# A change to a kernel

A Trainium2 kernel in raw Bass for eight cores. Each change is traced through the code before it is run; then its result is given, and at the end why.

## The inputs

From the reference program:

~~~python
kernel_name = 'mk_flamingo_gated_d1_seqx_r4_00dab9'
~~~

The reference program's inputs, by name, type and shape, before any split over the cores:

~~~text
x: float32 [4, 512, 512]
ctx_512: float32 [4, 512, 128]
g_xattn: float32 [1]
g_ffn: float32 [1]
L0_xattn_Wq: float32 [512, 512]
L0_xattn_Wkv_expand: float32 [1024, 128]
L0_xattn_Wout: float32 [512, 512]
L0_ffn_w_gating: float32 [2, 512, 2048]
L0_ffn_w_linear: float32 [2048, 512]
~~~

## The kernel

This version passes the check below. Parts that the changes do not touch are left out, as marked.

~~~python
from contextlib import ExitStack
import concourse.bass as bass
from concourse import mybir
F32 = mybir.dt.float32
F16 = mybir.dt.float16
BF16 = mybir.dt.bfloat16
FP8 = mybir.dt.float8e4
U16 = mybir.dt.uint16
I32 = mybir.dt.int32
ALU = mybir.AluOpType
ACT = mybir.ActivationFunctionType
AX = mybir.AxisListType
CORES = 8
P = 128
HEADS = 4
HD = P // HEADS
HALF = P // 2
ROWS = 3
EPS = 1e-5
MASKED = -1.0e30
DUMMY = 1.0e4
A_SCALE = 2.0**-8
BITS_MAGIC = 1.5 * 2.0**30
LEAST_BINADE = 1.5 * 2.0**-6
TO_THREE_BITS = 2.0**20
HIGHEST_BITS = 0x4040
def flamingo_core(nc, x, ctxT, key_weight, g_xattn, g_ffn, wqT, wkvT, woT, w_gating, w_linear, out):
    T, D = x.shape
    L, S = ctxT.shape
    F = w_linear.shape[0]
    TT, KT, KD, GROUPS, FT = T // P, S // P, D // P, D // P, F // P
    SCALE = float(HD) ** -0.5
    assert L == P and T == 256 and S == 2 * T and D == 512 and F == 2048
    MAX_UNITS = [(0, 1), (1, 0), (0, 0), (0, 2), (0, 3), (1, 2), (1, 1), (1, 3)]
    PAIR_SLOTS = [0, 1, 2, 0, 1, 2, 0, 1, 2, 0, 1, 2, 0, 1, 0, 1]
    HEAD_PAIRS = [(0, 1), (2, 3)]
    NEG_BATCHES = [(slice(0, 5), 4), (slice(5, 8), 7)]
    UNITS = [(0, (0, 1)), (0, (2, 3)), (1, (0, )), (1, (1, )), (1, (2, )), (1, (3, ))]
    KEY_COLUMNS = [[(1, HALF, slice(0, HALF)), (0, 0, slice(HALF, HALF + P))],
                   [(3, HALF, slice(0, HALF)), (2, 0, slice(HALF, HALF + P)), (1, 0, slice(HALF + P, HALF + 2 * P)),
                    (0, 0, slice(HALF + 2 * P, HALF + 3 * P))]]
    WIDTHS = [HALF + P, 3 * P + HALF]
    ADDED = (2, 3, 4)
    WIDTH = 1024
    SLICES, PARTS = F // WIDTH, 6
    CHUNKS = SLICES * PARTS
    CHUNK = 2 * WIDTH
    LANDED = [16 * (1 + (c % PARTS < 4)) for c in range(CHUNKS)]
    QUERIES = [(1, slice(0, P)), (0, slice(0, T)), (2, slice(0, T)), (3, slice(0, T)), (1, slice(P, T))]
    HALF_D = D // 2
    PIECE = CHUNK // 2
    PIECES = 2 * CHUNKS
    DVE_PIECES = (8, 9, 10, 11)
    ACT_PIECES = [n for n in range(PIECES) if n not in DVE_PIECES]
    WARM_UP, KEEP_WARM = 9, 8
    PAIRS = FT // 2
    SPLIT, LAST = 5, PAIRS - 1
    STEPS = ([(jp, tt, 1) for tt in range(TT) for jp in range(SPLIT)] + [(jp, 0, TT) for jp in range(SPLIT, LAST)]
             + [(LAST, tt, 1) for tt in range(TT)])
    OUT_PARTS = [(tt, c, c + D // 2) for tt in range(TT) for c in (0, D // 2)]
    OUTS = len(OUT_PARTS)
    SLICE_PAIRS = PAIRS // SLICES
    with ExitStack() as stack:
        def sb(name, shape, dt):
            return stack.enter_context(nc.sbuf_tensor(name, shape, dt))
        def sem(name):
            return stack.enter_context(nc.semaphore(name))
        wq = sb("wq", [P, KD, D], F32)
        wkv = sb("wkv", [P, 2 * D], F32)
        wk, wv = wkv[:, 0:D], wkv[:, D:2 * D]
        wo = sb("wo", [P, KD, D], F32)
        w_raw = sb("w_raw", [P, CHUNKS, CHUNK], F32)
        w_up = sb("w_up", [P, SLICES, 2, KD, WIDTH], FP8)
        w_down = sb("w_down", [P, FT, D], FP8)
        x_res = sb("x_res", [P, TT, D], F32)
        normed = sb("normed", [P, TT, D], F32)
        hT = sb("hT", [P, KD, T], F32)
        ctx = sb("ctx", [P, S], F32)
        kT = sb("kT", [P, GROUPS, S], F32)
# ... lines 80 to 87 left out
        attT = sb("attT", [P, GROUPS, T], F32)
        h2T = sb("h2T", [P, KD, T], FP8)
        ident = sb("ident", [P, P], F32)
        ident_bf = sb("ident_bf", [P, P], BF16)
# ... lines 92 to 109 left out
        out_tile = values[:, 0:TT, :]
        probs = [[probs0, wq[:, 0:3, :].rearrange("p k o -> p (k o)").rearrange("p (h n c) -> p h n c", h=HEADS, n=2)],
                 probs1]
        normed_8 = hT[:, 0, :].bitcast(FP8).rearrange("p (i d) -> p i d", i=TT)
        added = [hT[:, 2:4, :].rearrange("p k t -> p (k t)").rearrange("p (h t) -> p h t", h=HEADS),
                 normed[:, 0, :].rearrange("p (h t) -> p h t", h=HEADS)]
        inverse = normed[:, 1, :].rearrange("p (i t) -> p i t", i=2)
        seen_bits = ctx[:, :].bitcast(I32)
        binades = kT[:, 0:2, :].rearrange("p g s -> p (g s)").bitcast(BF16)
        quad_a = stack.enter_context(nc.psum_tensor("quad_a", [P, HEADS, 512], F32))
        quad_b = stack.enter_context(nc.psum_tensor("quad_b", [P, HEADS, 512], F32))
        ps_keys = [quad_a[:, g, :] for g in range(GROUPS)]
        ps_hT = [[quad_b[:, 0, 0:T], quad_b[:, 1, 0:T]], [quad_a[:, 0, 0:T], quad_a[:, 0, T:2 * T]]]
        ps_max = [quad_a[:, 0:2, :], quad_a[:, 2:4, :], quad_b[:, 0:2, :]]
        ps_small = quad_b[:, 2, :]
        ps_queries = [quad_b[:, b, :] for b in (3, 2, 2, 3, 3)]
        ps_values = [quad_b[:, b, :] for b in (3, 2, 2, 3)]
        ps_neg = [quad_b[:, 2, :], quad_a[:, 3, :]]
        ps_scores = quad_b
        ps_att = [quad_a[:, 0, :], quad_a[:, 1, :]]
        ps_out = [quad_a[:, 2, :], quad_a[:, 3, :]]
        ps_h2T = ps_out
        ps_y = ps_att
        ps_bits = quad_a[:, 2, 0:1]
        const_step, consts_ready = sem("const_step"), sem("consts_ready")
        small_in, small_ps, weights_ready, gates_ready, dummy_ready = (
            sem(n) for n in ("small_in", "small_ps", "weights_ready", "gates_ready", "dummy_ready"))
        x_in = [sem(f"x_in{i}") for i in range(TT)]
        ctx_in, wk_landed, wv_landed, wq_first, wo_landed = (
            sem(n) for n in ("ctx_in", "wk_landed", "wv_landed", "wq_first", "wo_landed"))
        wq_second = sem("wq_second")
        chunk_in = [sem(f"chunk_in{c}") for c in range(CHUNKS)]
        conv_dve, conv_act = sem("conv_dve"), sem("conv_act")
        ln1_stats, ln1_rstd, h1_ready = sem("ln1_stats"), sem("ln1_rstd"), sem("h1_ready")
        ln2_stats, ln2_rstd, h2_ready = sem("ln2_stats"), sem("ln2_rstd"), sem("h2_ready")
        hT_copied = sem("hT_copied")
        h1T_ps, hT_ready, h2T_ps, h2T_ready = (sem(n) for n in ("h1T_ps", "hT_ready", "h2T_ps", "h2T_ready"))
        k_ps, k_ready, q_ps, q_ready, v_ps, v_ready = (
            sem(n) for n in ("k_ps", "k_ready", "q_ps", "q_ready", "v_ps", "v_ready"))
        max_ps, max_ready, neg_step, neg_ps, neg_ready = (
            sem(n) for n in ("max_ps", "max_ready", "neg_step", "neg_ps", "neg_ready"))
        scores_ps, exp_ready, tri_ready, pv_done = (
            sem(n) for n in ("scores_ps", "exp_ready", "tri_ready", "pv_done"))
        add_step, added_ready = sem("add_step"), sem("added_ready")
        inverse_ready, att_ready = sem("inverse_ready"), sem("att_ready")
        proj_ps, x2_ready = sem("proj_ps"), sem("x2_ready")
        up_ps, gelu_ready, act_step, act_ready = (sem(n) for n in ("up_ps", "gelu_ready", "act_step", "act_ready"))
        y_ps, y_ready, out_ready, out_stored = sem("y_ps"), sem("y_ready"), sem("out_ready"), sem("out_stored")
        bits_joined, bits_folded, bits_ready, bits_ps, finite_known = (
            sem(n) for n in ("bits_joined", "bits_folded", "bits_ready", "bits_ps", "finite_known"))
        binade_step, piece_sum, pieces_rounded = sem("binade_step"), sem("piece_sum"), sem("pieces_rounded")
        general_gate_ps, general_ff1_ps, general_gelu, general_step, general_act = (
            sem(n) for n in ("general_gate_ps", "general_ff1_ps", "general_gelu", "general_step", "general_act"))
        general_y_ps, general_y, general_out, general_stored = (
            sem(n) for n in ("general_y_ps", "general_y", "general_out", "general_stored"))
        block = stack.enter_context(nc.Block())
        def chunk_home(c):
            m, part = c // PARTS, c % PARTS
            if part < 4:
                return w_up[:, m, part // 2, part % 2 * 2:part % 2 * 2 + 2, :].rearrange("p k f -> p (k f)")
            j = KD * (2 * m + part - 4)
            return w_down[:, j:j + KD, :].rearrange("p j d -> p (j d)")
        def piece_home(n):
            return chunk_home(n // 2)[:, PIECE * (n % 2):PIECE * (n % 2) + PIECE]
        def piece_raw(n):
            return w_raw[:, n // 2, PIECE * (n % 2):PIECE * (n % 2) + PIECE]
        def wait_converted(queue, first, end):
            act_done = [n for n in ACT_PIECES if first <= n < end]
            dve_done = [n for n in DVE_PIECES if first <= n < end]
            if act_done:
                queue.wait_ge(conv_act, ACT_PIECES.index(act_done[-1]) + 1)
            if dve_done:
                queue.wait_ge(conv_dve, DVE_PIECES.index(dve_done[-1]) + 1)
        def rounded_bf(c, width):
            return w_raw[:, c, :].bitcast(BF16)[:, 1::2].rearrange("p (a b) -> p a b", b=width)
        def unit_places(i):
            tt, groups = UNITS[i]
            return tt, groups, probs[tt][i % 2]
        def step_places(n):
            jp, tt, tiles = STEPS[n]
            t = slice(P * tt, P * (tt + tiles))
            if tiles == 1:
                bank = quad_b[:, 2 * (jp % 2) + tt if jp == LAST else n % 4, :]
                both = bank.rearrange("p (i j t) -> p i j t", i=2, j=2)
            else:
                first = 2 * (jp % 2)
                both = quad_b[:, first:first + 2, :].rearrange("p i (j t) -> p i j t", j=2)
            return both[:, 0], both[:, 1], gelu[n % 2][:, :, t], aT[:, 2 * jp:2 * jp + 2, t]
        def free_after(n):
            jp, tt, tiles = STEPS[n]
            if jp < SPLIT:
                return max(n - 3, 0)
            pair = jp - SPLIT
            return 2 * SPLIT - 2 + 2 * pair if pair < 2 else 2 * SPLIT + pair - 1
        def unless_finite(queue, general_path):
            queue.wait_ge(finite_known, 1)
            finite = queue.value_load(all_finite[0:1, 0:1], min_val=0, max_val=1)
            with queue.If(finite == 0):
                general_path()
        @block.sync
        def _(sp):
            def load_chunk(c):
                m, part = c // PARTS, c % PARTS
                if part < 4:
                    k = part % 2 * 2 * P
                    dst = w_raw[:, c, :].rearrange("p (k f) -> p k f", k=2)
                    for f in (0, WIDTH // 2):
                        src = w_gating[part // 2, k:k + 2 * P, WIDTH * m + f:WIDTH * m + f + WIDTH // 2]
                        sp.dma_start(dst[:, :, f:f + WIDTH // 2], src.rearrange("(k p) f -> p k f", p=P)
                                     ).then_inc(chunk_in[c], 16)
                else:
                    j = D * (2 * m + part - 4)
                    sp.dma_start(w_raw[:, c, :].rearrange("p (j d) -> p j d", d=D),
                                 w_linear[j:j + D, :].rearrange("(j p) d -> p j d", p=P)).then_inc(chunk_in[c], 16)
            sp.dma_start(ctx[:, :], ctxT).then_inc(ctx_in, 16)
            sp.dma_start(wk, wkvT[:, 0:D]).then_inc(wk_landed, 16)
            sp.dma_start(x_res[:, 0, :], x[0:P, :]).then_inc(x_in[0], 16)
            sp.dma_start(x_res[:, 1, :], x[P:2 * P, :]).then_inc(x_in[1], 16)
            sp.dma_start(small[:, 0:P], key_weight.rearrange("p o -> o p")).then_inc(small_in, 16)
            for i, g_in in enumerate((g_xattn, g_ffn)):
                sp.dma_start(small[:, P + i:P + i + 1], g_in.rearrange("(o a) -> o a", o=1)).then_inc(small_in, 16)
            sp.dma_start(wv, wkvT[:, D:2 * D]).then_inc(wv_landed, 16)
            sp.dma_start(wq[:, :, 0:HALF_D], wqT[:, 0:HALF_D].rearrange("(k p) o -> p k o", p=P)).then_inc(wq_first, 16)
            sp.dma_start(wq[:, :, HALF_D:D], wqT[:, HALF_D:D].rearrange("(k p) o -> p k o", p=P)).then_inc(wq_second, 16)
            for c in range(CHUNKS):
                if c == 5:
                    sp.dma_start(wo[:, :, :], woT.rearrange("(k p) o -> p k o", p=P)).then_inc(wo_landed, 16)
                load_chunk(c)
            for i, (tt, c0, c1) in enumerate(OUT_PARTS):
                sp.wait_ge(out_ready, i + 1)
                sp.dma_start(out[P * tt:P * tt + P, c0:c1], out_tile[:, tt, c0:c1]).then_inc(out_stored, 16)
            def general_path():
                for tt in range(TT):
                    sp.wait_ge(general_out, tt + 1)
                    sp.dma_start(out[P * tt:P * tt + P, :], out_tile[:, tt, :]).then_inc(general_stored, 16)
                sp.wait_ge(general_stored, 16 * TT)
            unless_finite(sp, general_path)
            sp.wait_ge(out_stored, 16 * OUTS)
        @block.tensor
        def _(pe):
            def transpose_tile(tt):
                for i, dst in enumerate(ps_hT[tt]):
                    for k in (2 * i, 2 * i + 1):
                        last = nc.tensor.transpose(dst[:, P * (k % 2):P * (k % 2) + P], normed[:, tt, P * k:P * k + P],
                                                   ident[:, :])
                    last.then_inc(h1T_ps, 1)
            def turn(tt):
                pe.wait_ge(h2_ready, tt + 1)
                for k in range(KD):
                    last = nc.tensor.matmul(ps_h2T[tt][:, P * k:P * k + P], normed_8[:, tt, P * k:P * k + P],
                                            ident_8[:, :], start=True, stop=True)
                last.then_inc(h2T_ps, 1)
            def by_head(bank, weights, moving, first, final):
                for h in range(HEADS):
                    last = nc.tensor.matmul(bank[HD * h:HD * h + HD, :], weights[:, h::HEADS], moving, start=first,
                                            stop=final, tile_position=(0, HD * h), skip_group_check=True)
                return last
            def spread_small():
                nc.tensor.matmul(ps_small[:, 0:1], small[:, 0:P], ones[0:1, 0:1], start=True, stop=True)
                nc.tensor.matmul(ps_small[:, 1:3], ones[0:1, :], small[:, P:P + 2], start=True, stop=True
                                 ).then_inc(small_ps, 1)
            def project_keys(g):
                by_head(ps_keys[g], wk[:, P * g:P * g + P], ctx[:, :], True, True).then_inc(k_ps, 1)
            def project_queries(i):
                g, t = QUERIES[i]
                for k in range(KD):
                    last = by_head(ps_queries[i][:, 0:t.stop - t.start], wq[:, k, P * g:P * g + P], hT[:, k, t], k == 0,
                                   k == KD - 1)
                last.then_inc(q_ps, 1)
            def project_values(kt):
                nc.tensor.matmul(ps_values[kt], ctx[:, P * kt:P * kt + P], wv[:, :], start=True, stop=True
                                 ).then_inc(v_ps, 1)
            def max_pair(i):
                tt, g = MAX_UNITS[i // 2]
                before = [j for j in range(i) if PAIR_SLOTS[j] == PAIR_SLOTS[i]]
                if before:
                    pe.wait_ge(max_ready, before[-1] + 1)
                for h in HEAD_PAIRS[i % 2]:
                    rows = slice(HD * h, HD * h + HD)
                    last = nc.tensor.matmul(ps_max[PAIR_SLOTS[i]][:, h % 2, 0:2 * P * (tt + 1)],
                                            qT[rows, g, P * tt:P * tt + P], kT[rows, g, 0:2 * P * (tt + 1)],
                                            start=True, stop=True)
                last.then_inc(max_ps, 1)
            def max_unit(u):
                max_pair(2 * u)
                max_pair(2 * u + 1)
            def transpose_negated(batch):
                pe.wait_ge(neg_step, 4 * (batch + 1))
                dst, tiles = ps_neg[batch].bitcast(BF16), NEG_BATCHES[batch][0]
                for i, tile in enumerate(range(tiles.start, tiles.stop)):
                    last = nc.tensor.transpose(dst[:, P * i:P * i + P], neg[:, tile, :, :].rearrange("p h r -> p (h r)"),
                                               ident_bf[:, :])
                last.then_inc(neg_ps, 1)
            def scores_unit(i):
                if i > 0:
                    pe.wait_ge(exp_ready, 2 * i)
                tt, groups, _ = unit_places(i)
                first = True
                for n, g in enumerate(groups):
                    for kt, q, columns in KEY_COLUMNS[tt]:
                        dst = slice(WIDTHS[tt] * n + columns.start, WIDTHS[tt] * n + columns.stop)
                        for h in range(HEADS):
                            rows = slice(HD * h, HD * h + HD)
                            nc.tensor.matmul(ps_scores[:, h, dst], kT[rows, g, P * kt:P * kt + P],
                                             qT[rows, g, P * tt + q:P * tt + P], start=first, stop=False,
                                             skip_group_check=True)
                        first = False
                tiles = slice(GROUPS * tt + groups[0], GROUPS * tt + groups[0] + len(groups))
                for is_all in (False, True):
                    for h in range(HEADS):
                        rows = slice(HD * h, HD * h + ROWS)
                        dst = ps_scores[:, h, 0:WIDTHS[tt] * len(groups)].rearrange("p (n c) -> p n c", n=len(groups))
                        moving = negT[rows, tiles, 0 if is_all else HALF:P]
                        if not is_all:
                            dst = dst[:, :, 0:HALF]
                        elif tt == 0:
                            dst = dst[:, :, HALF:HALF + P]
                        else:
                            dst = dst[:, 0, HALF:HALF + 3 * P].rearrange("p (k t) -> p k t", k=3)
                            moving = moving.broadcast_to([ROWS, 3, P])
                        last = nc.tensor.matmul(dst, ones_bf[rows, :], moving, start=False, stop=True,
                                                skip_group_check=True, tile_position=(HD * h, 0))
                last.then_inc(scores_ps, 1)
            def values_unit(i):
                pe.wait_ge(tri_ready, i + 1)
                tt, groups, weights = unit_places(i)
                bank = ps_att[i % 2]
                for n, g in enumerate(groups):
                    tiles = sorted(KEY_COLUMNS[tt])
                    for kt, q, columns in tiles:
                        for is_sum in (False, True):
                            if is_sum and i in ADDED:
                                continue
                            for h in range(HEADS):
                                c = P * g + HD * h
                                weight = ones[:, 0:HD] if is_sum else values[:, kt, c:c + HD]
                                dst = slice(T * is_sum + P * n + q, T * is_sum + P * n + P)
                                last = nc.tensor.matmul(bank[HD * h:HD * h + HD, dst], weight,
                                                        weights[:, h, n, columns],
                                                        start=(kt == 0 and not is_sum),
                                                        stop=(kt == tiles[-1][0]),
                                                        tile_position=(0, HD * h), skip_group_check=True)
                if i not in ADDED:
                    last.then_inc(pv_done, 1)
            def added_unit(i):
                pe.wait_ge(added_ready, ADDED.index(i) + 1)
                for h in range(HEADS):
                    last = nc.tensor.matmul(ps_att[i % 2][HD * h:HD * h + HD, T:T + P], ones[:, 0:HD],
                                            added[i % 2][:, h, :], start=False, stop=True,
                                            tile_position=(0, HD * h), skip_group_check=True)
                last.then_inc(pv_done, 1)
            def project_out(g, tt):
                last = nc.tensor.matmul(ps_out[tt], attT[:, g, P * tt:P * tt + P], wo[:, g, :], start=(g == 0),
                                        stop=(g == GROUPS - 1))
                if g == GROUPS - 1:
                    last.then_inc(proj_ps, 1)
            def up(n):
# ... lines 367 to 369 left out
                gates, factors, _, _ = step_places(n)
                for i, dst in enumerate((gates, factors)):
                    for jj in range(2):
                        m, f = jp // SLICE_PAIRS, P * ((2 * jp + jj) % (2 * SLICE_PAIRS))
                        for k in range(KD):
                            last = nc.tensor.matmul(dst[:, jj, :], w_up[:, m, i, k, f:f + P],
                                                    h2T[:, k, P * tt:P * (tt + tiles)],
                                                    start=(k == 0), stop=(k == KD - 1))
                last.then_inc(up_ps, 1)
            def down(n):
                jp, first, tiles = STEPS[n]
                pe.wait_ge(act_ready, n + 1)
                for tt in range(first, first + tiles):
                    for j in (2 * jp, 2 * jp + 1):
                        last = nc.tensor.matmul(ps_y[tt], aT[:, j, P * tt:P * tt + P], w_down[:, j, :],
                                                start=(j == 0), stop=(j == FT - 1))
                        if j == FT - 1:
                            last.then_inc(y_ps, 1)
            def keep_busy(bank, times):
                for _ in range(times):
                    nc.tensor.matmul(bank[:, 0:P], ones[:, :], ones[:, :], start=True, stop=True)
            pe.wait_ge(const_step, 3)
            keep_busy(quad_b[:, 3, :], WARM_UP)
            pe.wait_ge(ctx_in, 16)
            pe.wait_ge(wk_landed, 16)
            for g in range(GROUPS):
                project_keys(g)
# ... lines 397 to 403 left out
            transpose_tile(1)
            pe.wait_ge(wq_first, 16)
            pe.wait_ge(hT_ready, 1)
            pe.wait_ge(hT_copied, 1)
# ... lines 408 to 414 left out
            max_unit(0)
            pe.wait_ge(wv_landed, 16)
            project_values(0)
            pe.wait_ge(q_ready, 2)
# ... lines 419 to 423 left out
            project_queries(3)
            pe.wait_ge(q_ready, 3)
            max_unit(3)
            project_values(1)
            pe.wait_ge(q_ready, 4)
            max_unit(4)
            project_queries(4)
            max_unit(5)
            pe.wait_ge(v_ready, 2)
            project_values(2)
            pe.wait_ge(q_ready, 5)
            project_values(3)
            pe.wait_ge(v_ready, 3)
            transpose_negated(0)
            max_unit(6)
            pe.wait_ge(neg_ready, 1)
            pe.wait_ge(v_ready, KT)
            pe.wait_ge(max_ready, 12)
            scores_unit(0)
            max_unit(7)
            scores_unit(1)
            pe.wait_ge(max_ready, 15)
            values_unit(0)
            transpose_negated(1)
            scores_unit(2)
            values_unit(1)
            pe.wait_ge(neg_ready, 2)
            scores_unit(3)
            pe.wait_ge(wo_landed, 16)
            pe.wait_ge(att_ready, 1)
            project_out(0, 0)
            project_out(1, 0)
            values_unit(2)
            scores_unit(4)
            added_unit(2)
            pe.wait_ge(att_ready, 2)
            project_out(2, 0)
            project_out(3, 0)
            values_unit(3)
            scores_unit(5)
            added_unit(3)
            pe.wait_ge(att_ready, 3)
            project_out(0, 1)
            values_unit(4)
            pe.wait_ge(att_ready, 4)
            project_out(1, 1)
            added_unit(4)
            turn(0)
            values_unit(5)
            pe.wait_ge(exp_ready, 2 * len(UNITS))
            wait_converted(pe, 0, 8)
            pe.wait_ge(h2T_ready, 1)
            up(0)
            pe.wait_ge(att_ready, 5)
            project_out(2, 1)
            pe.wait_ge(att_ready, 6)
            project_out(3, 1)
# ... lines 481 to 485 left out
            down(1)
            wait_converted(pe, 2 * PARTS, 2 * PARTS + 8)
            up(4)
            wait_converted(pe, 10, 12)
# ... lines 490 to 494 left out
            up(6)
            wait_converted(pe, 2 * PARTS + 8, 2 * PARTS + 10)
            down(4)
            up(7)
# ... lines 499 to 509 left out
            down(10)
            wait_converted(pe, 2 * PARTS + 10, 2 * PARTS + 12)
            down(11)
            pe.wait_ge(bits_ready, 2)
# ... lines 514 to 516 left out
            def general_slice(m):
                if m == 0:
                    pe.wait_ge(y_ready, OUTS)
                pe.wait_ge(pieces_rounded, PARTS * (m + 1))
                for jp in range(SLICE_PAIRS * m, SLICE_PAIRS * (m + 1)):
                    first = 2 * (jp - SLICE_PAIRS * m)
                    if jp >= 2:
                        pe.wait_ge(general_step, jp - 1)
                    for i, done in ((0, general_gate_ps), (1, general_ff1_ps)):
                        for jj in range(2):
                            j = first + jj
                            for k in range(KD):
                                last = nc.tensor.matmul(quad_b[:, 2 * (jp % 2) + i, T * jj:T * jj + T],
                                                        rounded_bf(PARTS * m + 2 * i + k // 2, WIDTH)[
                                                            :, k % 2, P * j:P * j + P],
                                                        h2T[:, k, :], start=(k == 0), stop=(k == KD - 1))
                        last.then_inc(done, 1)
                    pe.wait_ge(general_act, jp + 1)
                    for jj in range(2):
                        j = 2 * jp + jj
                        for tt in range(TT):
                            last = nc.tensor.matmul(ps_y[tt], aT[:, j, P * tt:P * tt + P],
                                                    rounded_bf(PARTS * m + 4 + j // KD % 2, D)[:, j % KD, :],
                                                    start=(j == 0), stop=(j == FT - 1))
                if m == SLICES - 1:
# ... lines 542 to 548 left out
        def _(act):
            def copy(dst, src, done):
                nc.scalar.activation(dst, src, ACT.Copy).then_inc(done, 1)
            def keys_copy(g):
                act.wait_ge(k_ps, g + 1)
                copy(kT[:, g, :], ps_keys[g], k_ready)
            def queries_copy(i):
                act.wait_ge(q_ps, i + 1)
                g, t = QUERIES[i]
                copy(qT[:, g, t], ps_queries[i][:, 0:t.stop - t.start], q_ready)
            def values_copy(kt):
                act.wait_ge(v_ps, kt + 1)
                copy(values[:, kt, :], ps_values[kt], v_ready)
            def negated_copy(batch):
                act.wait_ge(neg_ps, batch + 1)
                tiles = NEG_BATCHES[batch][0]
                copy(negT[:, tiles, :].rearrange("p i t -> p (i t)"),
                     ps_neg[batch].bitcast(BF16)[:, 0:P * (tiles.stop - tiles.start)], neg_ready)
            def exp_unit(i):
                tt, groups, weights = unit_places(i)
                scores = ps_scores[:, :, 0:len(groups) * WIDTHS[tt]].rearrange("p h (n c) -> p h n c", n=len(groups))
                first = KEY_COLUMNS[tt][-1][2].start
                act.wait_ge(scores_ps, i + 1)
                if i >= 4:
                    act.wait_ge(pv_done, i - 1)
                nc.scalar.activation(weights[:, :, :, 0:first], scores[:, :, :, 0:first], ACT.Exp, scale=SCALE
                                     ).then_inc(exp_ready, 1)
                nc.scalar.activation(weights[:, :, :, first:WIDTHS[tt]], scores[:, :, :, first:WIDTHS[tt]], ACT.Exp,
                                     bias=dummy_bias[:, 0:1], scale=SCALE).then_inc(exp_ready, 1)
            def convert(n):
                act.wait_ge(chunk_in[n // 2], LANDED[n // 2])
                nc.scalar.activation(piece_home(n), piece_raw(n), ACT.Copy, saturate=False).then_inc(conv_act, 1)
            def second_layernorm(tt):
                act.wait_ge(h2T_ps, tt + 1)
                nc.scalar.activation(h2T[:, :, P * tt:P * tt + P], ps_h2T[tt].rearrange("p (k t) -> p k t", k=KD),
                                     ACT.Copy, saturate=False).then_inc(h2T_ready, 1)
            def gelu_step(n):
                gates, _, gelus, _ = step_places(n)
                act.wait_ge(up_ps, n + 1)
                if n >= 2:
                    act.wait_ge(act_step, n - 1)
                nc.scalar.activation(gelus, gates, ACT.Gelu_apprx_tanh).then_inc(gelu_ready, 1)
            for g in range(GROUPS):
                keys_copy(g)
            act.wait_ge(small_ps, 1)
            copy(weights0[:, :], ps_small[:, 0:1], weights_ready)
            nc.scalar.activation(gate[:, :], ps_small[:, 1:3], ACT.Tanh).then_inc(gates_ready, 1)
            act.wait_ge(h1T_ps, 2)
            copy(hT[:, 2:4, 0:P], ps_hT[0][1].rearrange("p (k t) -> p k t", k=2), hT_copied)
            act.wait_ge(h1T_ps, 4)
            copy(hT[:, :, P:2 * P], quad_a[:, 0, :].rearrange("p (k t) -> p k t", k=KD), hT_copied)
            queries_copy(0)
            queries_copy(1)
            values_copy(0)
            queries_copy(2)
            convert(0)
            queries_copy(3)
            convert(1)
            values_copy(1)
# ... lines 608 to 613 left out
            convert(4)
            act.wait_ge(dummy_ready, 1)
            exp_unit(0)
            convert(5)
# ... lines 618 to 628 left out
            exp_unit(5)
            act.wait_ge(gates_ready, 1)
            nc.scalar.activation(table_loader[:, :], gate[:, 0:1], ACT.Gelu_apprx_tanh)
            convert(16)
# ... lines 633 to 653 left out
            for tt, c0, c1 in OUT_PARTS:
                act.wait_ge(y_ps, tt + 1)
                nc.scalar.activation(y_bf[tt][:, c0:c1], ps_y[tt][:, c0:c1], ACT.Copy, scale=1.0 / A_SCALE
                                     ).then_inc(y_ready, 1)
            def general_path():
                for jp in range(PAIRS):
                    act.wait_ge(general_gate_ps, jp + 1)
                    if jp >= 2:
                        act.wait_ge(general_step, jp - 1)
                    nc.scalar.activation(gelu[jp % 2], quad_b[:, 2 * (jp % 2), :].rearrange("p (j t) -> p j t", j=2),
                                         ACT.Gelu_apprx_tanh).then_inc(general_gelu, 1)
                act.wait_ge(out_ready, OUTS)
                act.wait_ge(general_y_ps, 1)
                for tt in range(TT):
                    nc.scalar.activation(y_bf[tt], ps_y[tt], ACT.Copy, scale=1.0 / A_SCALE).then_inc(general_y, 1)
            unless_finite(act, general_path)
        @block.vector
        def _(dve):
            def statistics(tt, made):
                nc.vector.bn_stats(stats[:, tt, :], x_res[:, tt, :]).then_inc(made, 1)
                dve.wait_ge(made, 2 * tt + 1)
                nc.vector.bn_aggr(moments[:, tt, :], stats[:, tt, :]).then_inc(made, 1)
            def normal(tt, normal_tile, rstd_made, done):
                dve.wait_ge(rstd_made, 2 * tt + 2)
                nc.vector.tensor_scalar(normal_tile[:, tt, :], x_res[:, tt, :], moments[:, tt, 0:1],
                                        rstd[:, tt:tt + 1], ALU.subtract, ALU.mult, saturate=False).then_inc(done, 1)
# ... lines 680 to 692 left out
                maxima, rest = row_max[:, tiles, :], max_rest[:, tiles, :]
                parts = [neg[:, tiles, :, r] for r in range(ROWS)]
                dve.wait_ge(max_ready, 2 * (unit + 1))
                nc.vector.tensor_scalar(parts[0], maxima, -1.0, None, ALU.mult).then_inc(neg_step, 1)
                dve.wait_ge(neg_step, 4 * batch + 1)
                nc.vector.scalar_tensor_tensor(out=rest, in0=maxima, scalar=-1.0, in1=parts[0], op0=ALU.mult,
                                               op1=ALU.subtract).then_inc(neg_step, 1)
                dve.wait_ge(neg_step, 4 * batch + 2)
                nc.vector.tensor_copy(parts[1], rest).then_inc(neg_step, 1)
                dve.wait_ge(neg_step, 4 * batch + 3)
                nc.vector.tensor_tensor(parts[2], rest, parts[1], ALU.subtract).then_inc(neg_step, 1)
            def divide(i):
                tt, groups, _ = unit_places(i)
                bank, count, g = ps_att[i % 2], P * len(groups), groups[0]
                dve.wait_ge(pv_done, i + 1)
                nc.vector.reciprocal(inverse[:, i % 2, 0:count], bank[:, T:T + count]).then_inc(inverse_ready, 1)
                dve.wait_ge(inverse_ready, i + 1)
                nc.vector.tensor_tensor(attT[:, g:g + len(groups), P * tt:P * tt + P],
                                        bank[:, 0:count].rearrange("p (g t) -> p g t", t=P),
                                        inverse[:, i % 2, 0:count].rearrange("p (g t) -> p g t", t=P), ALU.mult
                                        ).then_inc(att_ready, 1)
            def residual(tt):
                dve.wait_ge(proj_ps, tt + 1)
                nc.vector.scalar_tensor_tensor(out=x_res[:, tt, :], in0=ps_out[tt], scalar=gate[:, 0:1],
                                               in1=x_res[:, tt, :], op0=ALU.mult, op1=ALU.add).then_inc(x2_ready, 1)
                dve.wait_ge(x2_ready, tt + 1)
                statistics(tt, ln2_stats)
            def convert(n):
                dve.wait_ge(chunk_in[n // 2], LANDED[n // 2])
                nc.vector.tensor_copy(piece_home(n), piece_raw(n), saturate=False).then_inc(conv_dve, 1)
            def join_bits(first, end):
                for c in range(first, end):
                    wait_converted(dve, 2 * c, 2 * c + 2)
                    if c == 0:
                        continue
                    if c >= 2:
                        dve.wait_ge(bits_joined, c - 1)
                    before = chunk_home(0).bitcast(I32) if c == 1 else seen_bits
                    nc.vector.tensor_tensor(seen_bits, before, chunk_home(c).bitcast(I32), ALU.bitwise_or
                                            ).then_inc(bits_joined, 1)
            def activations(n):
                _, factors, gelus, result = step_places(n)
                dve.wait_ge(gelu_ready, n + 1)
                nc.vector.scalar_tensor_tensor(out=result, in0=factors, scalar=A_SCALE, in1=gelus,
                                               op0=ALU.mult, op1=ALU.mult).then_inc(act_step, 1)
                dve.wait_ge(act_step, n + 1)
                bits = result.bitcast(U16)
                nc.vector.tensor_scalar(bits, bits, BITS_MAGIC, BITS_MAGIC, ALU.add, ALU.subtract
                                        ).then_inc(act_ready, 1)
            for tt in range(TT):
                dve.wait_ge(x_in[tt], 16)
                statistics(tt, ln1_stats)
            normal(0, normed, ln1_rstd, h1_ready)
            normal(1, normed, ln1_rstd, h1_ready)
            dve.wait_ge(h1T_ps, 1)
            nc.vector.tensor_copy(hT[:, 0:2, 0:P], ps_hT[0][0].rearrange("p (k t) -> p k t", k=2)).then_inc(hT_ready, 1)
            dve.wait_ge(consts_ready, 4)
            for u in range(5):
                max_unit(u)
            negated_max(0)
            max_unit(5)
            max_unit(6)
            max_unit(7)
            negated_max(1)
            divide(0)
            divide(1)
            convert(8)
            convert(9)
            divide(2)
            convert(10)
            dve.wait_ge(gates_ready, 1)
            residual(0)
            divide(3)
            normal(0, normed_8, ln2_rstd, h2_ready)
            convert(11)
            dve.wait_ge(v_ps, KT)
            join_bits(0, 6)
            divide(4)
            divide(5)
            activations(0)
            residual(1)
            activations(1)
            normal(1, normed_8, ln2_rstd, h2_ready)
            activations(2)
            activations(3)
            join_bits(6, 7)
            activations(4)
            join_bits(7, 8)
            activations(5)
            join_bits(8, 9)
            activations(6)
            join_bits(9, 10)
            activations(7)
            activations(8)
            join_bits(10, 11)
            activations(9)
            join_bits(11, 12)
            activations(10)
            dve.wait_ge(bits_joined, CHUNKS - 1)
            words = CHUNK // 4
            for i in range(3):
                words //= 2
                if i:
                    dve.wait_ge(bits_folded, i)
                nc.vector.tensor_tensor(seen_bits[:, 0:words], seen_bits[:, 0:words], seen_bits[:, words:2 * words],
                                        ALU.bitwise_or).then_inc(bits_folded, 1)
            dve.wait_ge(bits_folded, 3)
            folded = seen_bits[:, 0:words].bitcast(U16)
            nc.vector.tensor_scalar(folded, folded, HIGHEST_BITS, None, ALU.bitwise_and).then_inc(bits_ready, 1)
            dve.wait_ge(bits_ready, 1)
            nc.vector.tensor_reduce(most_bits[:, :], folded, axis=AX.X, op=ALU.max).then_inc(bits_ready, 1)
            activations(11)
            activations(12)
            activations(13)
            dve.wait_ge(bits_ps, 1)
            nc.vector.tensor_scalar(all_finite[:, :], ps_bits, 0.0, None, ALU.is_equal).then_inc(finite_known, 1)
            for i, (tt, c0, c1) in enumerate(OUT_PARTS):
                dve.wait_ge(y_ready, i + 1)
                nc.vector.scalar_tensor_tensor(out=out_tile[:, tt, c0:c1], in0=y_bf[tt][:, c0:c1], scalar=gate[:, 1:2],
                                               in1=x_res[:, tt, c0:c1], op0=ALU.mult, op1=ALU.add
                                               ).then_inc(out_ready, 1)
            def general_path():
                for m in range(SLICES):
                    for i in range(PARTS):
                        n = PARTS * m + i
                        raw, rounded = w_raw[:, n, :], w_raw[:, n, :].bitcast(BF16)[:, 1::2]
                        if n >= 1:
                            dve.wait_ge(pieces_rounded, n)
                        nc.vector.tensor_scalar(binades.bitcast(U16), raw.bitcast(U16)[:, 1::2],
                                                0x7F80, 0x40, ALU.bitwise_and, ALU.bitwise_or).then_inc(binade_step, 1)
                        dve.wait_ge(binade_step, 2 * n + 1)
                        nc.vector.tensor_scalar(binades, binades, LEAST_BINADE, TO_THREE_BITS, ALU.max, ALU.mult
                                                ).then_inc(binade_step, 1)
                        dve.wait_ge(binade_step, 2 * n + 2)
                        nc.vector.tensor_tensor(raw, raw, binades, ALU.add).then_inc(piece_sum, 1)
                        dve.wait_ge(piece_sum, n + 1)
                        nc.vector.tensor_tensor(rounded, raw, binades, ALU.subtract).then_inc(pieces_rounded, 1)
                    for jp in range(SLICE_PAIRS * m, SLICE_PAIRS * (m + 1)):
                        pair = aT[:, 2 * jp:2 * jp + 2, :]
                        dve.wait_ge(general_ff1_ps, jp + 1)
                        dve.wait_ge(general_gelu, jp + 1)
                        nc.vector.scalar_tensor_tensor(out=pair, in0=quad_b[:, 2 * (jp % 2) + 1, :].rearrange(
                            "p (j t) -> p j t", j=2), scalar=A_SCALE, in1=gelu[jp % 2], op0=ALU.mult, op1=ALU.mult
                            ).then_inc(general_step, 1)
                        dve.wait_ge(general_step, jp + 1)
                        bits = pair.bitcast(U16)
                        nc.vector.tensor_scalar(bits, bits, BITS_MAGIC, BITS_MAGIC, ALU.add, ALU.subtract
                                                ).then_inc(general_act, 1)
                dve.wait_ge(out_stored, 16 * OUTS)
                for tt in range(TT):
                    dve.wait_ge(general_y, tt + 1)
                    nc.vector.scalar_tensor_tensor(out=out_tile[:, tt, :], in0=y_bf[tt], scalar=gate[:, 1:2],
                                                   in1=x_res[:, tt, :], op0=ALU.mult, op1=ALU.add
                                                   ).then_inc(general_out, 1)
            unless_finite(dve, general_path)
        @block.gpsimd
        def _(pool):
            def inverse_deviation(stats_made, rstd_made, tt):
                one = rstd[:, tt:tt + 1]
                pool.wait_ge(stats_made, 2 * tt + 2)
                nc.gpsimd.tensor_scalar(one, moments[:, tt, 1:2], EPS, None, ALU.add).then_inc(rstd_made, 1)
                pool.wait_ge(rstd_made, 2 * tt + 1)
                nc.gpsimd.tensor_tensor(one, one, minus_half[:, :], ALU.pow).then_inc(rstd_made, 1)
            nc.gpsimd.memset(ones[:, :], 1.0).then_inc(const_step, 1)
            nc.gpsimd.memset(ident[:, :], 0.0).then_inc(const_step, 1)
            nc.gpsimd.memset(minus_half[:, :], -0.5).then_inc(const_step, 1)
            nc.gpsimd.memset(mask[:, :], 0.0).then_inc(const_step, 1)
            nc.gpsimd.memset(ones_bf[:, :], 1.0).then_inc(const_step, 1)
            nc.gpsimd.memset(neg[:, :, :, :], 0.0).then_inc(const_step, 1)
            pool.wait_ge(const_step, 6)
            nc.gpsimd.affine_select(out=ident[:, :], in_=ident[:, :], compare_op=ALU.not_equal, fill=1.0, base=0,
                                    pattern=[[-1, P]], channel_multiplier=1).then_inc(consts_ready, 1)
            nc.gpsimd.affine_select(out=mask[:, :], in_=mask[:, :], compare_op=ALU.is_ge, fill=MASKED, base=2 * P + 1,
                                    pattern=[[-1, KT * P]], channel_multiplier=2).then_inc(consts_ready, 1)
            pool.wait_ge(consts_ready, 1)
            nc.gpsimd.tensor_copy(ident_bf[:, :], ident[:, :]).then_inc(consts_ready, 1)
            nc.gpsimd.tensor_copy(ident_8[:, :], ident[:, :], saturate=False).then_inc(consts_ready, 1)
            for tt in range(TT):
                inverse_deviation(ln1_stats, ln1_rstd, tt)
            pool.wait_ge(weights_ready, 1)
            nc.gpsimd.tensor_scalar(dummy_bias[:, :], weights0[:, :], 1.0, DUMMY, ALU.subtract, ALU.mult
                                    ).then_inc(dummy_ready, 1)
            def cut_probabilities(i):
                tt, _, weights = unit_places(i)
                pool.wait_ge(exp_ready, 2 * (i + 1))
                tile = weights[:, :, :, 0:P].rearrange("p h n (k q) -> p (h n) k q", k=2)
                nc.gpsimd.affine_select(out=tile, in_=tile, compare_op=ALU.is_ge, fill=0.0, base=1,
                                        pattern=[[0, tile.shape[1]], [0, 2], [2, HALF]], channel_multiplier=-1
                                        ).then_inc(tri_ready, 1)
            def add_probabilities(i):
                weights, total = unit_places(i)[2], added[i % 2]
                last, third, second, first = (weights[:, :, 0, columns] for _, _, columns in KEY_COLUMNS[1])
                before = ADDED.index(i)
                pool.wait_ge(tri_ready, i + 1)
                if before >= 2:
                    pool.wait_ge(pv_done, i - 1)
                nc.gpsimd.tensor_tensor(total, first, second, ALU.add).then_inc(add_step, 1)
                pool.wait_ge(add_step, 2 * before + 1)
                nc.gpsimd.tensor_tensor(total, total, third, ALU.add).then_inc(add_step, 1)
                pool.wait_ge(add_step, 2 * before + 2)
                nc.gpsimd.tensor_tensor(total[:, :, HALF:P], total[:, :, HALF:P], last, ALU.add).then_inc(added_ready, 1)
            for i in range(5):
                cut_probabilities(i)
                if i in ADDED:
                    add_probabilities(i)
            inverse_deviation(ln2_stats, ln2_rstd, 0)
            cut_probabilities(5)
            inverse_deviation(ln2_stats, ln2_rstd, 1)
def kernel(x, ctx_512, g_xattn, g_ffn, L0_xattn_Wq, L0_xattn_Wkv_expand, L0_xattn_Wout, L0_ffn_w_gating,
# ... lines 902 to 905 left out
    def interleave(w):
        rows, cols = w.shape
        return w.reshape(rows, cols // P, HEADS, HD).transpose(0, 1, 3, 2).reshape(rows, cols)
    x, ctx = np.asarray(x), np.asarray(ctx_512)
    wkvT = np.asarray(L0_xattn_Wkv_expand).T
    half = wkvT.shape[1] // 2
    shared = {
# ... lines 913 to 915 left out
        "wkvT": np.concatenate([interleave(wkvT[:, :half]), wkvT[:, half:]], axis=1),
        "woT": np.asarray(L0_xattn_Wout).T,
        "w_gating": L0_ffn_w_gating,
        "w_linear": L0_ffn_w_linear,
    }
    shared = {name: np.ascontiguousarray(a) for name, a in shared.items()}
# ... lines 922 to 931 left out
    nc = bacc.Bacc("TRN2", target_bir_lowering=False, num_devices=1)
    order = ("x", "ctxT", "key_weight", "g_xattn", "g_ffn", "wqT", "wkvT", "woT", "w_gating", "w_linear")
    args = []
    for name in order:
        a = in_maps[0][f"in_{name}"]
        args.append(nc.dram_tensor(f"in_{name}", a.shape, mybir.dt.from_np(a.dtype), kind="ExternalInput").ap())
    out = nc.dram_tensor("out_tokens", in_maps[0]["in_x"].shape, F32, kind="ExternalOutput").ap()
    flamingo_core(nc, *args, out)
    r = run_bass_kernel_spmd(nc, in_maps, core_ids=list(range(CORES)))
    parts = [r.results[core]["out_tokens"] for core in range(CORES)]
    return np.stack([np.stack([parts[2 * b], parts[2 * b + 1]], axis=1).reshape(x.shape[1:])
                     for b in range(x.shape[0])])
~~~

## The check

Each version is built for the chip and then run in the instruction-level simulator with its race detector on. The run must end, and the outputs must be finite and agree with the reference within bounds. A version can fail by a data race, a semaphore race, a deadlock, NaN or inf, wrong values, a read of memory that it has not written, or a refusal by the build. The simulator fills memory that was never written with NaN and refuses most reads of bytes that still belong to an earlier tile.

## Change 1, to the kernel above

~~~diff
--- before.py
+++ after.py
@@ -45,7 +45,8 @@
     SLICES, PARTS = F // WIDTH, 6
     CHUNKS = SLICES * PARTS
     CHUNK = 2 * WIDTH
-    LANDED = [16 * (1 + (c % PARTS < 4)) for c in range(CHUNKS)]
+    TRANSFERS = 4
+    LANDED = [16 * TRANSFERS] * CHUNKS
     QUERIES = [(1, slice(0, P)), (0, slice(0, T)), (2, slice(0, T)), (3, slice(0, T)), (1, slice(P, T))]
     HALF_D = D // 2
     PIECE = CHUNK // 2
@@ -208,19 +209,16 @@
                 general_path()
         @block.sync
         def _(sp):
-            def load_chunk(c):
+            def transfer(c, i):
                 m, part = c // PARTS, c % PARTS
                 if part < 4:
-                    k = part % 2 * 2 * P
-                    dst = w_raw[:, c, :].rearrange("p (k f) -> p k f", k=2)
-                    for f in (0, WIDTH // 2):
-                        src = w_gating[part // 2, k:k + 2 * P, WIDTH * m + f:WIDTH * m + f + WIDTH // 2]
-                        sp.dma_start(dst[:, :, f:f + WIDTH // 2], src.rearrange("(k p) f -> p k f", p=P)
-                                     ).then_inc(chunk_in[c], 16)
+                    k, f = part % 2 * 2 + i // 2, i % 2 * (WIDTH // 2)
+                    sp.dma_start(w_raw[:, c, WIDTH // 2 * i:WIDTH // 2 * (i + 1)],
+                                 w_gating[part // 2, P * k:P * k + P, WIDTH * m + f:WIDTH * m + f + WIDTH // 2]
+                                 ).then_inc(chunk_in[c], 16)
                 else:
-                    j = D * (2 * m + part - 4)
-                    sp.dma_start(w_raw[:, c, :].rearrange("p (j d) -> p j d", d=D),
-                                 w_linear[j:j + D, :].rearrange("(j p) d -> p j d", p=P)).then_inc(chunk_in[c], 16)
+                    j = D * (2 * m + part - 4) + P * i
+                    sp.dma_start(w_raw[:, c, D * i:D * i + D], w_linear[j:j + P, :]).then_inc(chunk_in[c], 16)
             sp.dma_start(ctx[:, :], ctxT).then_inc(ctx_in, 16)
             sp.dma_start(wk, wkvT[:, 0:D]).then_inc(wk_landed, 16)
             sp.dma_start(x_res[:, 0, :], x[0:P, :]).then_inc(x_in[0], 16)
@@ -233,8 +231,15 @@
             sp.dma_start(wq[:, :, HALF_D:D], wqT[:, HALF_D:D].rearrange("(k p) o -> p k o", p=P)).then_inc(wq_second, 16)
             for c in range(CHUNKS):
                 if c == 5:
-                    sp.dma_start(wo[:, :, :], woT.rearrange("(k p) o -> p k o", p=P)).then_inc(wo_landed, 16)
-                load_chunk(c)
+                    for k in range(KD):
+                        sp.wait_ge(chunk_in[4], 16 * (k + 1))
+                        sp.dma_start(wo[:, k, :], woT[P * k:P * k + P, :]).then_inc(wo_landed, 16)
+                for i in range(TRANSFERS):
+                    if c == 5:
+                        sp.wait_ge(wo_landed, 16 * (i + 1))
+                    elif c > 0:
+                        sp.wait_ge(chunk_in[c - 1], 16 * (i + 1))
+                    transfer(c, i)
             for i, (tt, c0, c1) in enumerate(OUT_PARTS):
                 sp.wait_ge(out_ready, i + 1)
                 sp.dma_start(out[P * tt:P * tt + P, c0:c1], out_tile[:, tt, c0:c1]).then_inc(out_stored, 16)
@@ -449,7 +454,7 @@
             values_unit(1)
             pe.wait_ge(neg_ready, 2)
             scores_unit(3)
-            pe.wait_ge(wo_landed, 16)
+            pe.wait_ge(wo_landed, 16 * KD)
             pe.wait_ge(att_ready, 1)
             project_out(0, 0)
             project_out(1, 0)
@@ -766,7 +771,7 @@
             normal(0, normed_8, ln2_rstd, h2_ready)
             convert(11)
             dve.wait_ge(v_ps, KT)
-            join_bits(0, 6)
+            join_bits(0, 2)
             divide(4)
             divide(5)
             activations(0)
@@ -774,15 +779,17 @@
             activations(1)
             normal(1, normed_8, ln2_rstd, h2_ready)
             activations(2)
+            join_bits(2, 3)
             activations(3)
-            join_bits(6, 7)
+            join_bits(3, 5)
             activations(4)
-            join_bits(7, 8)
+            join_bits(5, 6)
             activations(5)
+            join_bits(6, 8)
+            activations(6)
             join_bits(8, 9)
-            activations(6)
+            activations(7)
             join_bits(9, 10)
-            activations(7)
             activations(8)
             join_bits(10, 11)
             activations(9)
~~~

### Trace

1. The diff, hunk by hunk.
   - Constants: `TRANSFERS = 4`, and `LANDED` becomes 64 for each of the 12 chunks (it was 32 for parts 0 to 3 and 16 for parts 4 and 5).
   - SP: `load_chunk(c)` becomes `transfer(c, i)`, touching `w_raw`, `w_gating`, `w_linear` and `chunk_in[c]`.
   - SP: the `wo` load splits into four DMAs on `wo_landed`, each behind a wait on `chunk_in[4]`. Each chunk transfer from c = 1 waits on `chunk_in[c - 1]`, or on `wo_landed` at c = 5.
   - PE: the wait on `wo_landed` goes from 16 to `16 * KD` = 64.
   - DVE: the `join_bits` calls change ranges and places, touching `seen_bits` (over `ctx`), `bits_joined`, `conv_act` and `conv_dve`.

2. Do the four transfers cover the old bytes? CHUNK = 2048 and WIDTH // 2 = 512.
   - The old destination was `"p (k f) -> p k f"` with k = 2 and f = 1024.
   - For a gating part, i = 0 gives columns 0:512, k offset 0, f = 0. i = 1 gives 512:1024, f = 512. i = 2 gives 1024:1536, k offset 1, f = 0. i = 3 gives 1536:2048, f = 512. Column 1024 * (i // 2) + 512 * (i % 2) equals 512 * i, so the layout is unchanged.
   - The rows start at P * (part % 2 * 2 + i // 2). Part 3 with i = 3 reads rows 384:512 of 512.
   - The columns at m = 1, f = 512 are 1536:2048 of 2048.
   - For c = 11 (m = 1, part 5), i = 3: j = 512 * 3 + 384 = 1920, rows 1920:2048, destination columns 1536:2048. These are the rows and columns the old `"(j p) d -> p j d"` gave, and they are in bounds.
   - All are plain fp32 copies from DRAM to SBUF with 128 partitions, legal from SP.

3. Do readers of `w_raw` still wait for everything? `convert` on both engines uses `LANDED[n // 2]` = 64. Each chunk's semaphore receives exactly 4 * 16 = 64, so that wait is met only after all four transfers. The converted bytes have landed.

4. Is `wo` complete at its first read? Four DMAs write `wo[:, k, :]` for k = 0..3 and add 64 in total. PE's `pe.wait_ge(wo_landed, 16 * KD)` asks for 64 before `project_out(0, 0)`. KD = 512 // 128 = 4, so the count agrees.

5. Can the SP stream block for ever?
   - c = 0 issues four transfers with no wait.
   - c = 1 waits on `chunk_in[0]` at 16, 32, 48, 64, all supplied by DMAs already issued. c = 2, 3 and 4 do the same one chunk down.
   - At c = 5, `wo` waits on `chunk_in[4]`, already issued, and chunk 5 then waits on `wo_landed` at 16..64, already issued.
   - c = 6 waits on `chunk_in[5]`, and c = 11 on `chunk_in[10]`, ending at 64.
   - No wait depends on a compute engine or on a later DMA, so there is no cycle here. The output stores still follow the loop.

6. Which increment meets each new wait? SP first issues transfer(0, 0), (0, 1), (0, 2) and (0, 3), each with `.then_inc(chunk_in[c], 16)` on `chunk_in[0]`, with nothing between them. Next comes `sp.wait_ge(chunk_in[c - 1], 16 * (i + 1))` with c = 1, i = 0: a wait for 16 while increments totalling 64 are outstanding.
   - Does the shared queue fix which DMA supplies the 16? The Trainium skill's page "DMA: Bandwidth & Descriptors" says a DMA runs on up to 16 engines that each add their own part, and that completion is not FIFO per issuing engine. It adds that with two DMAs in flight on one semaphore, a threshold meant for the earlier can be filled by the later.
   - Here 16 can come from transfer(0, 0), from (0, 1), or from a mixture of all four. The 32 and 48 thresholds are ambiguous in the same way.
   - Only the 64 threshold has one meaning. The suspicion stays open.

7. Middle and last trips of the same pattern.
   - At c = 4, transfer(4, 0) is issued after `chunk_in[3]` reaches 16, transfer(4, 1) after 32, and so on. Those waits concern chunk 3, so the four increments of `chunk_in[4]` are not ordered among themselves.
   - The wait `sp.wait_ge(chunk_in[4], 16 * (k + 1))` at k = 0 then sees four candidate DMAs.
   - `wo_landed` at 16, 32 and 48 is likewise met by any of four `wo` DMAs, and `chunk_in[10]` at 16 before transfer(11, 0) repeats it.
   - The printed code before the change never waited part-way through a DMA semaphore: `x_in` has one semaphore per tile, `LANDED` was the full count, and `out_stored` and `general_stored` are waited at their totals.

8. Does the ambiguity also corrupt data? The partial waits only pace the issue of DMAs into disjoint slices of `w_raw` and `wo`. transfer(1, 0) writes columns of chunk 1, which nothing of chunk 0 touches. Readers wait for 64 (steps 3 and 4), so neither a memory race nor a wrong value follows. The fault is in the semaphore itself.

9. Does the `join_bits` schedule remain whole? The ranges are 0:2, 2:3, 3:5, 5:6, 6:8, 8:9, 9:10, 10:11, then the unchanged 11:12.
   - Chunk 0 only waits, chunk 1 makes the first increment, and chunks 2..11 wait for `c - 1`, which is 1..10. The total is 11 = `CHUNKS - 1`, as the later wait asks.
   - `before` at c = 1 is still `chunk_home(0)`, whose conversions were waited for in the same call.
   - `dve.wait_ge(v_ps, KT)` still precedes the first write to `ctx`, so PE's value projections have read it.

10. Could moving joins deadlock DVE against ACT? Every moved chunk is joined at or after its old place. Chunk 6 went from after `activations(3)` to after `activations(5)`, chunk 8 from after 5 to after 6, and chunk 9 from after 6 to after 7. Chunks 2 to 5 went from before `divide(4)` to after `activations(2)`, `(3)` and `(4)`. DVE therefore asks for conversions later. `bits_joined` is waited on only by DVE in the printed lines.

11. Did the waits that left the place before `divide(4)` protect something? `divide(4)` and `divide(5)` wait for `pv_done`, and `activations(0)` waits for `gelu_ready`. The latter follows `up_ps`, which follows PE's waits on `exp_ready` at 12 and on conversions 0..7. The writers of `attT`, `inverse` and `aT` keep those waits. Some tile declarations and ACT lines 633 to 653 are left out, so overlays there cannot be followed.

12. Weighing. Data coverage, full-count consumers, progress and the join order all close. The new partial thresholds on `chunk_in[c - 1]`, `chunk_in[4]` and `wo_landed` do not: several unordered DMA increments can meet each. The first is `chunk_in[0] >= 16`, reached early on every schedule. A semaphore race there is the forecast failure. The remaining doubt is whether the detector treats DMAs from one SP queue as completing in order, which the skill page contradicts.

Verdict before the run: it fails with a semaphore race (chance of passing: 21 in 100).

### Result

The version failed with a semaphore race.

~~~text
SemaphoreRace: SP (I-67) waits for semaphore $115 chunk_in0 >= 16, which can be met by SP (I-62) (incremented it to 16) and also by SP (I-65) (incremented it to 64): on hardware the wait may pass after either.
~~~

## Trying a fix

Step 6 found it: I-62 and I-65, first and fourth transfers of chunk 0, can both meet `chunk_in0 >= 16`. Step 7 names the same slip on other chunks and `wo_landed`. Each stage threshold needs one possible source: one semaphore per transfer position, with one DMA in flight.

~~~diff
--- before.py
+++ after.py
@@ -47,5 +47,5 @@
     CHUNK = 2 * WIDTH
     TRANSFERS = 4
-    LANDED = [16 * TRANSFERS] * CHUNKS
+    LANDED = [16 * (c + 1 + (c >= 5)) for c in range(CHUNKS)]
     QUERIES = [(1, slice(0, P)), (0, slice(0, T)), (2, slice(0, T)), (3, slice(0, T)), (1, slice(P, T))]
     HALF_D = D // 2
@@ -137,8 +137,8 @@
             sem(n) for n in ("small_in", "small_ps", "weights_ready", "gates_ready", "dummy_ready"))
         x_in = [sem(f"x_in{i}") for i in range(TT)]
-        ctx_in, wk_landed, wv_landed, wq_first, wo_landed = (
-            sem(n) for n in ("ctx_in", "wk_landed", "wv_landed", "wq_first", "wo_landed"))
+        ctx_in, wk_landed, wv_landed, wq_first = (
+            sem(n) for n in ("ctx_in", "wk_landed", "wv_landed", "wq_first"))
         wq_second = sem("wq_second")
-        chunk_in = [sem(f"chunk_in{c}") for c in range(CHUNKS)]
+        lane_in = [sem(f"lane_in{i}") for i in range(TRANSFERS)]
         conv_dve, conv_act = sem("conv_dve"), sem("conv_act")
         ln1_stats, ln1_rstd, h1_ready = sem("ln1_stats"), sem("ln1_rstd"), sem("h1_ready")
@@ -175,4 +175,7 @@
         def piece_raw(n):
             return w_raw[:, n // 2, PIECE * (n % 2):PIECE * (n % 2) + PIECE]
+        def wait_landed(queue, count):
+            for lane in lane_in:
+                queue.wait_ge(lane, count)
         def wait_converted(queue, first, end):
             act_done = [n for n in ACT_PIECES if first <= n < end]
@@ -216,8 +219,8 @@
                     sp.dma_start(w_raw[:, c, WIDTH // 2 * i:WIDTH // 2 * (i + 1)],
                                  w_gating[part // 2, P * k:P * k + P, WIDTH * m + f:WIDTH * m + f + WIDTH // 2]
-                                 ).then_inc(chunk_in[c], 16)
+                                 ).then_inc(lane_in[i], 16)
                 else:
                     j = D * (2 * m + part - 4) + P * i
-                    sp.dma_start(w_raw[:, c, D * i:D * i + D], w_linear[j:j + P, :]).then_inc(chunk_in[c], 16)
+                    sp.dma_start(w_raw[:, c, D * i:D * i + D], w_linear[j:j + P, :]).then_inc(lane_in[i], 16)
             sp.dma_start(ctx[:, :], ctxT).then_inc(ctx_in, 16)
             sp.dma_start(wk, wkvT[:, 0:D]).then_inc(wk_landed, 16)
@@ -233,11 +236,9 @@
                 if c == 5:
                     for k in range(KD):
-                        sp.wait_ge(chunk_in[4], 16 * (k + 1))
-                        sp.dma_start(wo[:, k, :], woT[P * k:P * k + P, :]).then_inc(wo_landed, 16)
+                        sp.wait_ge(lane_in[k], LANDED[4])
+                        sp.dma_start(wo[:, k, :], woT[P * k:P * k + P, :]).then_inc(lane_in[k], 16)
                 for i in range(TRANSFERS):
-                    if c == 5:
-                        sp.wait_ge(wo_landed, 16 * (i + 1))
-                    elif c > 0:
-                        sp.wait_ge(chunk_in[c - 1], 16 * (i + 1))
+                    if c > 0:
+                        sp.wait_ge(lane_in[i], LANDED[c] - 16)
                     transfer(c, i)
             for i, (tt, c0, c1) in enumerate(OUT_PARTS):
@@ -455,5 +456,5 @@
             pe.wait_ge(neg_ready, 2)
             scores_unit(3)
-            pe.wait_ge(wo_landed, 16 * KD)
+            wait_landed(pe, LANDED[4] + 16)
             pe.wait_ge(att_ready, 1)
             project_out(0, 0)
@@ -582,5 +583,5 @@
                                      bias=dummy_bias[:, 0:1], scale=SCALE).then_inc(exp_ready, 1)
             def convert(n):
-                act.wait_ge(chunk_in[n // 2], LANDED[n // 2])
+                wait_landed(act, LANDED[n // 2])
                 nc.scalar.activation(piece_home(n), piece_raw(n), ACT.Copy, saturate=False).then_inc(conv_act, 1)
             def second_layernorm(tt):
@@ -724,5 +725,5 @@
                 statistics(tt, ln2_stats)
             def convert(n):
-                dve.wait_ge(chunk_in[n // 2], LANDED[n // 2])
+                wait_landed(dve, LANDED[n // 2])
                 nc.vector.tensor_copy(piece_home(n), piece_raw(n), saturate=False).then_inc(conv_dve, 1)
             def join_bits(first, end):
~~~

Each DMA on a `lane_in` semaphore is issued only after the previous one there has added its full 16, so every threshold has one source, and later increments follow the counted ones. Counts run 16 to 80 for chunks 0 to 4, 96 for `wo`, and 112 to 208 for chunks 5 to 11. Semaphores become fewer. The remaining risk is a tile overlay in left-out lines exposed by the moved joins; it weighs little. Chance of passing: 88 in 100.

The patched version passed the check.

The run confirms that the race is gone and that no second fault showed; the patched version was not run on a chip. The patch cures the fault. It gives up a little pacing freedom: SP issues in order, so a late transfer on one `lane_in` semaphore holds back everything behind it, where any 16, 32 or 48 counts from the four DMAs before used to let the first, second or third transfer go. The moved `join_bits` calls stayed in and passed with the rest.

## Why change 1 failed

The deciding rule: among DMAs on one semaphore, an increment that a wait for at least a count did not count is safe only when it is ordered after the wait, or after the increments that the wait counted. Four DMAs in flight on one semaphore meet neither condition. The Trainium skill's DMA page supplies the ground, since completion is not FIFO per issuing engine. Before the change a gating chunk's semaphore also had two DMAs, but its printed waits asked for the full 32.

On a chip (not run) the early wait would only alter pacing. The transfers write disjoint slices, and the readers ask for all 64 through `LANDED` and `16 * KD`. The code thus indicates that only the checker objects.

The trace in hindsight. Step 6 decided it, naming the exact wait, `chunk_in[0]` at 16 with 64 outstanding, and the four transfers that could meet it. Step 11 admits that ACT lines and tile declarations are left out. Step 7 speaks only for printed waits, and the wait on `small_in` is not among those.

The failing result settles the doubt in step 12: the detector does not treat DMAs from the one SP queue as completing in order. The further partial waits of step 7, on `chunk_in[4]`, `wo_landed` and `chunk_in[10]`, were not reached by the message. The patched version has none of them, since each `lane_in` semaphore keeps one DMA in flight. It leaves the `join_bits` order alone, which fits the closures in steps 9 and 10.

To carry over. When a load is split into several DMAs on one semaphore, check every wait below the full total: each increment that it does not count must be ordered after that wait, or after the increments that it counts. Otherwise different completions can meet that wait, even when it merely paces the queue. Issuing each DMA only after the previous one's full count, as the patch does, is one way to get that order.
